# Attention phase: rescheduling the shared PSUM work uses across the sixteen steps, and moving the embedding-row split one turn earlier

A Trainium2 kernel in raw Bass, reviewed for correctness before it was run.

## The reference

~~~python
import numpy as np
import jax
import jax.numpy as jnp
def _softmax(x, axis=-1):
    return jax.nn.softmax(x, axis=axis)
def _gelu(x):
    return jax.nn.gelu(x, approximate=True)
def _silu(x):
    return jax.nn.silu(x)
def _sigmoid(x):
    return jax.nn.sigmoid(x)
def _layernorm(x, axis=-1, eps=1e-05):
    m = jnp.mean(x, axis=axis, keepdims=True)
    v = jnp.var(x, axis=axis, keepdims=True)
    return (x - m) / jnp.sqrt(v + eps)
def _scatter_add(tgt, idx, src, axis=0):
    return tgt.at[idx].add(src)
def _segment_sum(src, seg, n):
    return jax.ops.segment_sum(src, seg, n)
kernel_name = 'mk_lm_tower_d1_tok_ids2048_r4_9b2d18'
def setup_inputs(seed: int=0):
    np.random.seed(seed)
    _w = jnp.asarray
    def _rec_inputs():
        import jax
        import jax.numpy as jnp
        _rk = jax.random.key(seed)
        x = jax.random.randint(jax.random.fold_in(_rk, 1), (64, 128), 0, 127998, jnp.int32)
        return x
    x = _rec_inputs()
    def _L0_tok_setup():
        import jax, jax.numpy as jnp
        import numpy as np
        VOCAB, D_MODEL, RANK = (32000, 512, 16)
        B, S = (4, 1024)
        key = jax.random.key(seed)
        k1, k2, k3, k4 = jax.random.split(key, 4)
        x = jax.random.randint(k1, (B, S), 0, VOCAB, dtype=jnp.int64)
        base_weight = jax.random.normal(k2, (VOCAB, D_MODEL), dtype=jnp.float32) * 0.02
        lora_A = jax.random.normal(k3, (RANK, VOCAB), dtype=jnp.float32) * 0.02
        lora_B = jax.random.normal(k4, (D_MODEL, RANK), dtype=jnp.float32) * 0.02
        return {'x': x, 'base_weight': base_weight, 'lora_A': lora_A, 'lora_B': lora_B}
    _L0_tok_all = _L0_tok_setup()
    _L0_tok_in = {k: v for k, v in _L0_tok_all.items() if k in ('base_weight', 'lora_A', 'lora_B')}
    del _L0_tok_all
    def _L0_attn_setup():
        import jax, jax.numpy as jnp
        import numpy as np
        import math
        D_MODEL = 512
        N_HEADS = 16
        Q_PROJ = D_MODEL // 4
        KV_PROJ = D_MODEL // 4
        DH = D_MODEL // N_HEADS
        LN_EPS = 1e-05
        def _layernorm(x, gamma, beta):
            mu = jnp.mean(x, axis=-1, keepdims=True)
            var = jnp.var(x, axis=-1, keepdims=True)
            return (x - mu) * jax.lax.rsqrt(var + LN_EPS) * gamma + beta
        key = jax.random.key(seed)
        ks = jax.random.split(key, 7)
        B, S = (2, 512)
        x = jax.random.normal(ks[0], (B, S, D_MODEL), dtype=jnp.float32)
        W_dq = 0.01 * jax.random.normal(ks[1], (D_MODEL, Q_PROJ), dtype=jnp.float32)
        W_uq = 0.01 * jax.random.normal(ks[2], (Q_PROJ, D_MODEL), dtype=jnp.float32)
        W_dkv = 0.01 * jax.random.normal(ks[3], (D_MODEL, KV_PROJ), dtype=jnp.float32)
        W_ukv = 0.01 * jax.random.normal(ks[4], (KV_PROJ, 2 * D_MODEL), dtype=jnp.float32)
        W_o = 0.01 * jax.random.normal(ks[5], (D_MODEL, D_MODEL), dtype=jnp.float32)
        q_ln_g = jnp.ones((Q_PROJ,), jnp.float32)
        q_ln_b = jnp.zeros((Q_PROJ,), jnp.float32)
        kv_ln_g = jnp.ones((KV_PROJ,), jnp.float32)
        kv_ln_b = jnp.zeros((KV_PROJ,), jnp.float32)
        return {'x': x, 'W_dq': W_dq, 'W_uq': W_uq, 'q_ln_g': q_ln_g, 'q_ln_b': q_ln_b, 'W_dkv': W_dkv, 'W_ukv': W_ukv, 'kv_ln_g': kv_ln_g, 'kv_ln_b': kv_ln_b, 'W_o': W_o}
    _L0_attn_all = _L0_attn_setup()
    _L0_attn_in = {k: v for k, v in _L0_attn_all.items() if k in ('W_dq', 'W_uq', 'q_ln_g', 'q_ln_b', 'W_dkv', 'W_ukv', 'kv_ln_g', 'kv_ln_b', 'W_o')}
    del _L0_attn_all
    def _L0_ffn_setup():
        import jax, jax.numpy as jnp
        import numpy as np
        B, S, EMB = (4, 512, 512)
        LAT, HID = (128, 256)
        E, K = (16, 8)
        SCALE = 2.5
        def _w(key, shape, fan_in):
            return jax.random.normal(key, shape, jnp.float32) * fan_in ** (-0.5)
        def _sqrelu(x):
            return jnp.square(jax.nn.relu(x))
        key = jax.random.key(seed)
        ks = jax.random.split(key, 11)
        return {'x': jax.random.normal(ks[0], (B, S, EMB), jnp.float32), 'sw1': _w(ks[1], (HID, EMB), EMB), 'swg': _w(ks[2], (HID, EMB), EMB), 'sw2': _w(ks[3], (EMB, HID), HID), 'rw1': _w(ks[4], (E, HID, LAT), LAT), 'rwg': _w(ks[5], (E, HID, LAT), LAT), 'rw2': _w(ks[6], (E, LAT, HID), HID), 'Wg': _w(ks[7], (E, EMB), EMB), 'Wdown': _w(ks[8], (LAT, EMB), EMB), 'Wup': _w(ks[9], (EMB, LAT), LAT), 'biases': jnp.zeros((E,), jnp.float32)}
    _L0_ffn_all = _L0_ffn_setup()
    _L0_ffn_in = {k: v for k, v in _L0_ffn_all.items() if k in ('sw1', 'swg', 'sw2', 'rw1', 'rwg', 'rw2', 'Wg', 'Wdown', 'Wup', 'biases')}
    del _L0_ffn_all
    return {'x': x, 'L0_tok_base_weight': _L0_tok_in['base_weight'], 'L0_tok_lora_A': _L0_tok_in['lora_A'], 'L0_tok_lora_B': _L0_tok_in['lora_B'], 'L0_attn_W_dq': _L0_attn_in['W_dq'], 'L0_attn_W_uq': _L0_attn_in['W_uq'], 'L0_attn_q_ln_g': _L0_attn_in['q_ln_g'], 'L0_attn_q_ln_b': _L0_attn_in['q_ln_b'], 'L0_attn_W_dkv': _L0_attn_in['W_dkv'], 'L0_attn_W_ukv': _L0_attn_in['W_ukv'], 'L0_attn_kv_ln_g': _L0_attn_in['kv_ln_g'], 'L0_attn_kv_ln_b': _L0_attn_in['kv_ln_b'], 'L0_attn_W_o': _L0_attn_in['W_o'], 'L0_ffn_sw1': _L0_ffn_in['sw1'], 'L0_ffn_swg': _L0_ffn_in['swg'], 'L0_ffn_sw2': _L0_ffn_in['sw2'], 'L0_ffn_rw1': _L0_ffn_in['rw1'], 'L0_ffn_rwg': _L0_ffn_in['rwg'], 'L0_ffn_rw2': _L0_ffn_in['rw2'], 'L0_ffn_Wg': _L0_ffn_in['Wg'], 'L0_ffn_Wdown': _L0_ffn_in['Wdown'], 'L0_ffn_Wup': _L0_ffn_in['Wup'], 'L0_ffn_biases': _L0_ffn_in['biases']}
def reference(x, L0_tok_base_weight, L0_tok_lora_A, L0_tok_lora_B, L0_attn_W_dq, L0_attn_W_uq, L0_attn_q_ln_g, L0_attn_q_ln_b, L0_attn_W_dkv, L0_attn_W_ukv, L0_attn_kv_ln_g, L0_attn_kv_ln_b, L0_attn_W_o, L0_ffn_sw1, L0_ffn_swg, L0_ffn_sw2, L0_ffn_rw1, L0_ffn_rwg, L0_ffn_rw2, L0_ffn_Wg, L0_ffn_Wdown, L0_ffn_Wup, L0_ffn_biases):
    import jax
    import jax.numpy as jnp
    def _L0_tok_ref(x, base_weight, lora_A, lora_B):
        import jax, jax.numpy as jnp
        import numpy as np
        VOCAB, D_MODEL, RANK = (32000, 512, 16)
        B, S = (4, 1024)
        base_out = base_weight[x]
        ar = lora_A.T[x]
        lora_out = jnp.einsum('bsr,dr->bsd', ar, lora_B)
        return base_out + lora_out
    def _L0_attn_ref(x, W_dq, W_uq, q_ln_g, q_ln_b, W_dkv, W_ukv, kv_ln_g, kv_ln_b, W_o):
        import jax, jax.numpy as jnp
        import numpy as np
        import math
        D_MODEL = 512
        N_HEADS = 16
        Q_PROJ = D_MODEL // 4
        KV_PROJ = D_MODEL // 4
        DH = D_MODEL // N_HEADS
        LN_EPS = 1e-05
        def _layernorm(x, gamma, beta):
            mu = jnp.mean(x, axis=-1, keepdims=True)
            var = jnp.var(x, axis=-1, keepdims=True)
            return (x - mu) * jax.lax.rsqrt(var + LN_EPS) * gamma + beta
        B, S, D = x.shape
        H, dh = (N_HEADS, DH)
        cq = _layernorm(x @ W_dq, q_ln_g, q_ln_b)
        Q = cq @ W_uq
        ckv = _layernorm(x @ W_dkv, kv_ln_g, kv_ln_b)
        KV = ckv @ W_ukv
        K, V = (KV[..., :D], KV[..., D:])
        q = Q.reshape(B, S, H, dh).transpose(0, 2, 1, 3)
        k = K.reshape(B, S, H, dh).transpose(0, 2, 1, 3)
        v = V.reshape(B, S, H, dh).transpose(0, 2, 1, 3)
        scores = jnp.einsum('bhqd,bhkd->bhqk', q, k) / math.sqrt(float(dh))
        causal = jnp.tril(jnp.ones((S, S), dtype=bool))
        scores = jnp.where(causal, scores, -jnp.inf)
        attn = jax.nn.softmax(scores, axis=-1)
        o = jnp.einsum('bhqk,bhkd->bhqd', attn, v)
        o = o.transpose(0, 2, 1, 3).reshape(B, S, D)
        return o @ W_o.T
    def _L0_ffn_ref(x, sw1, swg, sw2, rw1, rwg, rw2, Wg, Wdown, Wup, biases):
        import jax, jax.numpy as jnp
        import numpy as np
        B, S, EMB = (4, 512, 512)
        LAT, HID = (128, 256)
        E, K = (16, 8)
        SCALE = 2.5
        def _w(key, shape, fan_in):
            return jax.random.normal(key, shape, jnp.float32) * fan_in ** (-0.5)
        def _sqrelu(x):
            return jnp.square(jax.nn.relu(x))
        b, s, d = x.shape
        x2 = x.reshape(-1, d)
        shared = x2 @ sw1.T * _sqrelu(x2 @ swg.T) @ sw2.T
        xl = x2 @ Wdown.T
        probas = jax.nn.sigmoid(x2 @ Wg.T)
        _, idx = jax.lax.top_k(probas + biases, K)
        p = jnp.take_along_axis(probas, idx, axis=-1)
        p = p / p.sum(-1, keepdims=True) * SCALE
        T = x2.shape[0]
        w_dense = jnp.zeros((T, E), x2.dtype).at[jnp.arange(T)[:, None], idx].add(p)
        acc = jnp.zeros_like(xl)
        for e in range(E):
            ye = xl @ rw1[e].T * _sqrelu(xl @ rwg[e].T) @ rw2[e].T
            acc = acc + w_dense[:, e:e + 1] * ye
        out = shared + acc @ Wup.T
        return out.reshape(b, s, d)
    h = _L0_tok_ref(x, L0_tok_base_weight, L0_tok_lora_A, L0_tok_lora_B)
    h = h + _L0_attn_ref(_layernorm(h, axis=-1), L0_attn_W_dq, L0_attn_W_uq, L0_attn_q_ln_g, L0_attn_q_ln_b, L0_attn_W_dkv, L0_attn_W_ukv, L0_attn_kv_ln_g, L0_attn_kv_ln_b, L0_attn_W_o)
    h = h + _L0_ffn_ref(_layernorm(h, axis=-1), L0_ffn_sw1, L0_ffn_swg, L0_ffn_sw2, L0_ffn_rw1, L0_ffn_rwg, L0_ffn_rw2, L0_ffn_Wg, L0_ffn_Wdown, L0_ffn_Wup, L0_ffn_biases)
    return h
_drawn_inputs = setup_inputs
def setup_inputs(seed=0):
    import zlib
    import numpy as np
    out = dict(_drawn_inputs(seed))
    spreads = {'L0_attn_q_ln_g': (1.0, 0.6),
     'L0_attn_q_ln_b': (0.0, 0.8),
     'L0_attn_kv_ln_g': (1.0, 0.2),
     'L0_attn_kv_ln_b': (0.0, 0.1),
     'L0_ffn_biases': (0.0, 0.1)}
    factors = {'L0_attn_W_dq': 3.629, 'L0_attn_W_uq': 3.798}
    for name, (base, spread) in spreads.items():
        noise = np.random.default_rng([zlib.crc32(name.encode()), seed]).standard_normal(out[name].shape)
        drawn = base * np.exp(spread * noise) if base else spread * noise
        out[name] = jnp.asarray(drawn.astype(out[name].dtype))
    for name, factor in factors.items():
        out[name] = (out[name] * factor).astype(out[name].dtype)
    return out
~~~

## The kernel before

This version passed the check below.

Parts that the change does not touch are left out, as marked.

~~~python
import concourse.bass as bass
from concourse import mybir
from contextlib import ExitStack
F32 = mybir.dt.float32
F32R = mybir.dt.float32r
BF16 = mybir.dt.bfloat16
I32 = mybir.dt.int32
ALU = mybir.AluOpType
ACT = mybir.ActivationFunctionType
AX = mybir.AxisListType
P = 128
D = 512
DC = D // P
VOCAB, RANK = 32000, 16
HEADS = 16
DH = D // HEADS
HPC = P // DH
SEQS = 64
TILES = 4
TOK = TILES * P
GROUPS = SEQS // TILES
EPS = 1e-5
RSQRT_MAGIC = 0x5F3759DF
NEWTON_OPS = 4 + 3 * 4
MASKED = -1e30
W_DQKV = 0
W_UQ = W_DQKV + DC * 256
W_UK = W_UQ + D
W_UV = W_UK + D
W_O = W_UV + D
W_ATTN = W_O + DC * D
W_PIECES = (slice(0, W_UQ), slice(W_UQ, W_O), slice(W_O, W_ATTN))
def at_least(engine, semaphore, value):
    if not (isinstance(value, int) and value <= 0):
        engine.wait_ge(semaphore, value)
def wait_alone(engine, semaphore, value, passed):
    if not (isinstance(value, int) and value <= 0):
        engine.wait_ge(semaphore, value)
        engine.sem_inc(passed, 1)
def rsqrt_seed(dve, step, base, var, v, nhalf, bits, y):
    dve.tensor_scalar(v, var, EPS, None, ALU.add).then_inc(step, 1)
    dve.tensor_scalar(nhalf, var, EPS, -0.5, ALU.add, ALU.mult).then_inc(step, 1)
    dve.wait_ge(step, base + 1)
    dve.tensor_scalar(bits, v.bitcast(I32), 1, None, ALU.logical_shift_right).then_inc(step, 1)
    dve.wait_ge(step, base + 3)
    dve.tensor_scalar(y.bitcast(I32), bits, -1, RSQRT_MAGIC, ALU.mult, ALU.add).then_inc(step, 1)
def rsqrt_steps(pool, step, base, nhalf, t, y, passed, steps=range(3)):
    for k in steps:
        pool.wait_ge(step, base + 4 + 4 * k)
        pool.tensor_tensor(t, nhalf, y, ALU.mult).then_inc(step, 1)
        pool.wait_ge(step, base + 5 + 4 * k)
        pool.tensor_tensor(t, t, y, ALU.mult).then_inc(step, 1)
        wait_alone(pool, step, base + 6 + 4 * k, passed)
        pool.tensor_scalar(t, t, 1.5, None, ALU.add).then_inc(step, 1)
        pool.wait_ge(step, base + 7 + 4 * k)
        pool.tensor_tensor(y, y, t, ALU.mult).then_inc(step, 1)
def shift_of(pool, done, count, mean, y, t, shift, passed):
    pool.tensor_tensor(t, mean, y, ALU.mult).then_inc(done, 1)
    wait_alone(pool, done, 2 * count + 1, passed)
    pool.tensor_scalar(shift, t, -1.0, None, ALU.mult).then_inc(done, 1)
SLOTS = TILES * DC
INV_LAG, NORM_LAG, T_LAG, PV_LAG = 1, 1, 2, 4
MIDWAY = {1: (("art", 1), ("h", 0), ("h", 1)), 2: (("h", 2), ("v", 0)), 3: (("h", 3), ("q", 2)),
          4: (("v", 2),), 5: (("v", 3),), 7: (("out", 0), ("xt", 3)), 8: (("out", 1),),
          9: (("out", 2),), 14: (("k", 0),)}
END = {0: (("k", 1), ("art", 0)), 1: (("q", 1),), 2: (("v", 1),), 3: (("k", 2),),
       5: (("xt", 0), ("xt", 1)), 6: (("xt", 2),), 7: (("wd", 0), ("wd", 1)),
       9: (("q", 3), ("k", 3)), 10: (("out", 3),), 11: (("ct", 0), ("ct", 1)), 15: (("q", 0),)}
FRONT = ("art", "h", "xt", "wd", "ct")
STATS_AT, NORM_AT, C_NORM_AT = (2, 3), 5, 10
O_HI_AT = {11: 0, 14: 1, 0: 2, 4: 3}
O_LO_AT = {11: 0, 15: 1, 1: 2, 4: 3}
GATHER_AT, RSTD_AT, C_RSTD_AT = 5, 4, 9
INVERT_FIRST = (2, 4, 5, 7, 8, 9, 10, 11, 12, 14, 15)
ON_DVE = (("art", 1), ("q", 0), ("v", 1), ("v", 3))
K_ON_DVE = (2, 3, 1, 2)
SOON, LATER = ("k", "h", "ct", "v", "q", "art", "xt", "wd"), ("out",)
DRAINS = 2
def is_turn(n, which):
    return isinstance(n, int) and n == which
def has_part(n, part, i):
    if part == "out":
        return not (is_turn(n, -1) or is_turn(n, 0))
    if part in FRONT or (part in "qk" and i == 0):
        return not (is_turn(n, GROUPS - 1) or is_turn(n, GROUPS))
    return not (is_turn(n, -1) or is_turn(n, GROUPS))
def uses_of(n):
    return [use for step in range(SLOTS) for use in MIDWAY.get(step, ()) + END.get(step, ())
            if has_part(n, *use)]
def place(n, part, i):
    k = uses_of(n).index((part, i))
    start, first = len(uses_of(-1)), len(uses_of(0))
    each = len(uses_of(1))
    if is_turn(n, -1):
        before = 0
    elif is_turn(n, 0):
        before = start // 2
    elif is_turn(n, GROUPS):
        before = (start + first + each * (GROUPS - 2) + len(uses_of(GROUPS - 1))) // 2
    else:
        before = (each // 2) * n + (start + first - each) // 2
    return k % 2, before + k // 2
def attention_phase(nc, table, tok, lora_b, w_attn, ln, h2):
    with ExitStack() as ctx:
        def sb(name, shape, dt):
            return ctx.enter_context(nc.sbuf_tensor(name, shape, dt))
        def pb(name, shape, dt):
            return ctx.enter_context(nc.psum_tensor(name, shape, dt))
        def sem(name):
            return ctx.enter_context(nc.semaphore(name))
        ident = sb("ident", [P, P], F32)
        ident_r = sb("ident_r", [P, P], F32R)
        ident_b = sb("ident_b", [P, P], BF16)
        mask = sb("mask", [P, HPC, P], BF16)
        gains = sb("gains", [P, 4], F32)
        w_hi = sb("w_hi", [P, W_ATTN], F32R)
        w_lo = sb("w_lo", [P, W_ATTN], F32R)
        lora_raw = sb("lora_raw", [3 * RANK, D], F32)
        lora_hi = sb("lora_hi", [3 * RANK, D], F32R)
        lora_lo = sb("lora_lo", [3 * RANK, D], F32R)
        tok_raw = sb("tok_raw", [P, SEQS], I32)
        tok_neg = sb("tok_neg", [P, SEQS], I32)
        tok_fix = sb("tok_fix", [P, SEQS], I32)
        tok_now = sb("tok_now", [P, TILES], I32)
        gath = sb("gath", [P, TILES, D + RANK], F32)
        ar = sb("ar", [P, TILES, P], F32R)
        arT = sb("arT", [3 * RANK, TOK], F32R)
        h = sb("h", [P, TILES, D], F32)
        res_next = sb("res_next", [P, TILES, D], F32)
        res = sb("res", [P, TILES, D], F32)
        stats = sb("stats", [P, TILES, 6], F32)
        moments = sb("moments", [P, TILES, 2], F32)
        cstats = sb("cstats", [P, 2 * TILES, 6], F32)
        cmoments = sb("cmoments", [P, 2 * TILES, 2], F32)
        nw = sb("nw", [P, 5, 2 * TILES], F32)
        xn = sb("xn", [P, TILES, D], F32)
        xT_hi = sb("xT_hi", [P, DC, TOK], F32R)
        xT_lo = sb("xT_lo", [P, DC, TOK], F32R)
        c = sb("c", [P, TILES, 256], F32)
        cT = sb("cT", [P, 2, TOK], F32)
        cT_hi = sb("cT_hi", [P, 2, TOK], F32R)
        cT_lo = sb("cT_lo", [P, 2, TOK], F32R)
        qT = sb("qT", [P, DC, TOK], F32)
        k_diag = sb("k_diag", [P, DC, TILES, HPC, P], F32)
        raw = k_diag[:, :, :, :, :].rearrange("p a b c d -> p (a b c d)")[:, 0:W_ATTN]
        v = sb("v", [P, TILES, D], F32)
        probs = sb("probs", [P, 4, HPC, P], F32)
        nmax = sb("nmax", [P, 4, HPC], F32)
        total = sb("total", [P, 4, HPC], F32)
        inv = sb("inv", [P, 4, HPC], F32)
        pT = sb("pT", [P, 2, HPC * P], F32)
        oT_hi = sb("oT_hi", [P, DC, TOK], F32R)
        oT_lo = sb("oT_lo", [P, DC, TOK], F32R)
        ps_s = pb("ps_s", [P, 2, HPC, P], F32)
        ps_t = pb("ps_t", [P, 2, HPC * P], F32)
        ps_o = pb("ps_o", [P, 2, TOK], F32)
        work = pb("work", [P, 2, 512], F32)
        loaded = sem("loaded")
        w_loaded = [sem(f"w_loaded{i}") for i in range(len(W_PIECES))]
        lora_loaded = sem("lora_loaded")
        tok_loaded = sem("tok_loaded")
        consts = sem("consts")
        ident_done = sem("ident_done")
        ident_conv = sem("ident_conv")
        w_hi_done = sem("w_hi_done")
        w_lo_done = sem("w_lo_done")
        k_zeroed = sem("k_zeroed")
        lora_split = sem("lora_split")
# ... lines 169 to 216 left out
        def slots_of(n):
            return range(0 if is_turn(n, -1) or is_turn(n, GROUPS) else SLOTS)
        def has_slot(n, slot):
            if slot < 0:
                return not (is_turn(n, -1) or is_turn(n, 0))
            return slot in slots_of(n)
        @block.sync
        def _(sp):
# ... lines 225 to 231 left out
            sp.dma_start(lora_hi[RANK:2 * RANK, :].bitcast(F32),
                         lora_lo[RANK:2 * RANK, :].bitcast(F32)).then_inc(lora_placed, 16)
            def turn(n):
                if has_part(n, "out", 0):
                    for t in range(TILES):
# ... lines 237 to 245 left out
                if has_part(n, "h", 0):
                    for t in range(TILES):
# ... lines 248 to 250 left out
                        sp.dma_start(res_next[:, t, :], h[:, t, :]).then_inc(res_kept[t], 16)
            turn(-1)
            turn(0)
            with sp.Fori(1, GROUPS - 1) as n:
                turn(n)
            turn(GROUPS - 1)
            turn(GROUPS)
            for t in range(TILES):
                sp.wait_ge(stored[t], 16 * GROUPS)
        @block.gpsimd
        def _(pool):
# ... lines 262 to 284 left out
            def normalise_probs(n, s):
                pool.wait_ge(inv_done, SLOTS * n + s + 1)
                pool.tensor_tensor(probs[:, s % 4, :, :], probs[:, s % 4, :, :],
                                   inv[:, s % 4, :].rearrange("p (h o) -> p h o", o=1).to_broadcast([P, HPC, P]),
                                   ALU.mult).then_inc(probs_done, 1)
            def turn(n):
                ahead = has_part(n, "h", 0)
                for step in range(SLOTS):
                    if has_slot(n, step - NORM_LAG):
                        normalise_probs(n, step - NORM_LAG)
                    if step == GATHER_AT and ahead and not is_turn(n, GROUPS - 2):
                        wait_gathered(n + 1)
                        drained(pool, n, "h", TILES - 1)
                        gather(n + 2)
                        if is_turn(n, -1):
                            pool.wait_ge(w_lo_done, len(W_PIECES))
                            pool.memset(k_diag[:, :, :, :, :], 0.0).then_inc(k_zeroed, 1)
                    if step == RSTD_AT and ahead:
                        newton_of(2 * NEWTON_OPS * (n + 1), TILES)
                    if step == C_RSTD_AT and ahead:
                        newton_of(2 * NEWTON_OPS * (n + 1) + NEWTON_OPS, 2 * TILES)
            gather(0)
            turn(-1)
            turn(0)
            with pool.Fori(1, GROUPS - 2) as n:
                turn(n)
            for n in range(GROUPS - 2, GROUPS + 1):
                turn(n)
        @block.tensor
        def _(pe):
# ... lines 315 to 323 left out
            def ar_turn(n, j):
                if j == 0:
                    pe.wait_ge(ar_split, 3 * (n + 2))
                bank = bank_of(n, "art", j)
                for t in (2 * j, 2 * j + 1):
                    mm = pe.transpose(bank[:, (t % 2) * P:(t % 2 + 1) * P].bitcast(F32R),
                                      ar[:, t, :], ident_r[:, :])
                return mm
            def embed(n, t):
                if t % 2 == 0:
                    drained(pe, n, "art", t // 2)
                return pe.matmul(bank_of(n, "h", t), arT[:, t * P:(t + 1) * P], lora_hi[:, :],
                                 start=True, stop=True)
            def x_turn(n, t):
                pe.wait_ge(xn_done, TILES * (n + 1) + t + 1)
                bank = bank_of(n, "xt", t)
                for m in range(DC):
                    mm = pe.transpose(bank[:, m * P:(m + 1) * P], xn[:, t, m * P:(m + 1) * P],
                                      ident[:, :])
                return mm
            def down(n, j):
                bank = bank_of(n, "wd", j)
                for t in (2 * j, 2 * j + 1):
                    drained(pe, n, "xt", t)
                    for m in range(DC):
                        mm = split_matmul(bank[:, (t % 2) * 256:(t % 2 + 1) * 256],
# ... lines 350 to 352 left out
            def c_turn(n, j):
                pe.wait_ge(c_done, n + 2)
                bank = bank_of(n, "ct", j)
                for t in range(TILES):
                    mm = pe.transpose(bank[:, t * P:(t + 1) * P], c[:, t, j * P:(j + 1) * P],
                                      ident[:, :])
                return mm
            def up(n, part, i):
                if i == 0 and part != "v":
                    drained(pe, n, "ct", int(part == "k"))
                if part == "v":
                    a, b = pair(cT_hi, cT_lo, 1, i * P, (i + 1) * P), wts(W_UV, D)
# ... lines 365 to 403 left out
            def work_on(n, uses):
                for part, i in uses:
                    if has_part(n, part, i):
                        empty(pe, n, part, i)
                        if part == "art":
                            mm = ar_turn(n, i)
                        elif part == "h":
                            mm = embed(n, i)
                        elif part == "xt":
                            mm = x_turn(n, i)
                        elif part == "wd":
                            mm = down(n, i)
                        elif part == "ct":
                            mm = c_turn(n, i)
                        elif part == "out":
# ... lines 419 to 421 left out
                        mm.then_inc(work_full[place(n, part, i)[0]], 1)
            def turn(n):
                for step in range(SLOTS):
                    if step > 0 and has_slot(n, step):
                        scores(n, step)
                    work_on(n, MIDWAY.get(step, ()))
                    if has_slot(n, step - T_LAG):
                        probs_turn(n, step - T_LAG)
                    if has_slot(n, step - PV_LAG):
                        heads_out(n, step - PV_LAG)
                    if step == 0 and has_slot(n, 0):
                        scores(n, 0)
                    work_on(n, END.get(step, ()))
            pe.wait_ge(ident_conv, 2)
            pe.wait_ge(lora_placed, 16)
            pe.wait_ge(w_lo_done, len(W_PIECES))
            turn(-1)
            turn(0)
            with pe.Fori(1, GROUPS - 1) as n:
                turn(n)
            turn(GROUPS - 1)
            turn(GROUPS)
        @block.scalar
        def _(act):
            def ar_copy(n, j):
                was_read(act.activation(arT[:, 2 * j * P:(2 * j + 2) * P],
                                        bank_of(n, "art", j)[0:3 * RANK, 0:2 * P], ACT.Copy), n, "art", j)
            def x_hi(n, t):
                act.activation(xT_hi[:, :, t * P:(t + 1) * P],
                               bank_of(n, "xt", t).rearrange("p (m k) -> p m k", m=DC),
                               ACT.Copy).then_inc(xT_hi_done, 1)
            def c_hi(n, j):
                if j == 0:
                    full(act, n, "ct", j)
                else:
                    act.wait_ge(cT_done, 2 * (n + 1) + 1)
                act.activation(cT_hi[:, j, :], bank_of(n, "ct", j), ACT.Identity,
                               scale=gains[:, 2 * j:2 * j + 1],
                               bias=gains[:, 2 * j + 1:2 * j + 2]).then_inc(cT_hi_done, 1)
            def c_copy(n, j):
                was_read(act.activation(c[:, 2 * j:2 * j + 2, :].rearrange("p t k -> p (t k)"),
                                        bank_of(n, "wd", j), ACT.Copy), n, "wd", j)
            def q_copy(n, i):
                was_read(act.activation(qT[:, i, :], bank_of(n, "q", i), ACT.Copy, scale=DH ** -0.5),
                         n, "q", i)
            def k_copy(n, i):
                if is_turn(n, -1):
                    act.wait_ge(k_zeroed, 1)
                for j in range(K_ON_DVE[i], HPC):
# ... lines 471 to 492 left out
            def read_work(n, uses):
                for part, i in uses:
                    if part == "ct" and has_part(n, part, i):
                        c_hi(n, i)
                    elif (has_part(n, part, i) and part in ("art", "xt", "wd", "q", "k", "v")
                          and (part, i) not in ON_DVE):
                        full(act, n, part, i)
                        if part == "art":
                            ar_copy(n, i)
                        elif part == "xt":
                            x_hi(n, i)
                        elif part == "wd":
                            c_copy(n, i)
                        elif part == "q":
# ... lines 507 to 509 left out
                        else:
                            v_copy(n, i)
            def turn(n):
                if not is_turn(n, -1):
                    read_work(n - 1, END[SLOTS - 1])
                for step in range(SLOTS):
                    if step > 0:
                        read_work(n, END.get(step - 1, ()))
                    if step in O_HI_AT and has_slot(n, 0 if O_HI_AT[step] < 2 else -1):
                        o_hi(n, O_HI_AT[step])
                    if has_slot(n, step):
                        exps(n, step)
                    read_work(n, MIDWAY.get(step, ()))
                    if has_slot(n, step - T_LAG):
                        pT_copy(n, step - T_LAG)
# ... lines 525 to 527 left out
            act.wait_ge(loaded, 16)
            turn(-1)
            turn(0)
            with act.Fori(1, GROUPS - 1) as n:
                turn(n)
            turn(GROUPS - 1)
            turn(GROUPS)
        @block.vector
        def _(dve):
            def split_ar(g):
                for t in range(TILES):
                    dve.wait_ge(gathered[t], 16 * (g + 1))
# ... lines 540 to 570 left out
            def x_lo(n, t):
                dve.wait_ge(xT_hi_done, TILES * (n + 1) + t + 1)
                was_read(dve.tensor_tensor(xT_lo[:, :, t * P:(t + 1) * P],
                                           bank_of(n, "xt", t).rearrange("p (m k) -> p m k", m=DC),
                                           xT_hi[:, :, t * P:(t + 1) * P].bitcast(F32),
                                           ALU.subtract), n, "xt", t)
            def c_moment(n, j):
                drained(dve, n, "wd", j)
                for i in range(4):
                    dve.bn_stats(cstats[:, 4 * j + i, :],
# ... lines 581 to 585 left out
                dve.wait_ge(newton, 2 * NEWTON_OPS * (n + 2))
                for a in range(2 * TILES):
                    part = c[:, a // 2, (a % 2) * P:(a % 2 + 1) * P]
                    op = dve.tensor_scalar(part, part, cmoments[:, a, 0:1], nw[:, 4, a:a + 1],
                                           ALU.subtract, ALU.mult)
                op.then_inc(c_done, 1)
            def c_gain(n, j):
                if j == 1:
                    full(dve, n, "ct", j)
                else:
                    dve.wait_ge(cT_hi_done, 2 * (n + 1) + 1)
                dve.tensor_scalar(cT[:, j, :], bank_of(n, "ct", j), gains[:, 2 * j:2 * j + 1],
                                  gains[:, 2 * j + 1:2 * j + 2], ALU.mult, ALU.add).then_inc(cT_done, 1)
            def c_lo(n, j):
                dve.wait_ge(cT_done, 2 * (n + 1) + 2)
                dve.wait_ge(cT_hi_done, 2 * (n + 1) + j + 1)
                was_read(dve.tensor_tensor(cT_lo[:, j, :], cT[:, j, :], cT_hi[:, j, :].bitcast(F32),
                                           ALU.subtract), n, "ct", j)
            def v_copy(n, t):
                was_read(dve.tensor_copy(v[:, t, :], bank_of(n, "v", t)), n, "v", t)
            def q_copy(n, i):
                was_read(dve.tensor_scalar(qT[:, i, :], bank_of(n, "q", i), DH ** -0.5, None, ALU.mult),
                         n, "q", i)
            def ar_copy(n, j):
                was_read(dve.tensor_copy(arT[:, 2 * j * P:(2 * j + 2) * P],
                                         bank_of(n, "art", j)[0:3 * RANK, 0:2 * P]), n, "art", j)
            def k_copy(n, i):
                full(dve, n, "k", i)
                if is_turn(n, -1):
                    dve.wait_ge(k_zeroed, 1)
                for j in range(K_ON_DVE[i]):
                    op = dve.tensor_copy(k_diag[j * DH:(j + 1) * DH, i, :, j, :],
                                         bank_of(n, "k", i)[j * DH:(j + 1) * DH, :].rearrange("p (t k) -> p t k", t=TILES))
                was_read(op, n, "k", i, 1)
            def add_out(n, t):
                dve.wait_ge(res_loaded[t], 16 * n)
                full(dve, n, "out", t)
                was_read(dve.tensor_tensor(res[:, t, :], res[:, t, :], bank_of(n, "out", t), ALU.add),
                         n, "out", t)
            def row_max(g, s):
                dve.wait_ge(scores_full, SLOTS * g + s + 1)
                dve.tensor_reduce(nmax[:, s % 4, :], ps_s[:, s % 2, :, :], AX.X, ALU.max,
                                  negate=True).then_inc(max_done, 1)
            def invert_total(n, s):
                dve.wait_ge(exp_done, SLOTS * n + s + 1)
                dve.reciprocal(inv[:, s % 4, :], total[:, s % 4, :]).then_inc(inv_done, 1)
            def o_lo(n, m):
                dve.wait_ge(oT_hi_done, DC * (n - (m >= 2)) + m + 1)
                dve.tensor_tensor(oT_lo[:, m, :], ps_o[:, m % 2, :], oT_hi[:, m, :].bitcast(F32),
                                  ALU.subtract).then_inc(oT_lo_done, 1)
            def read_work(n, uses, parts):
                for part, i in uses:
                    if has_part(n, part, i) and part in parts:
                        if part == "k":
                            k_copy(n, i)
                        elif part == "out":
                            add_out(n, i)
                        elif part == "h":
                            h_add(n, i)
                        elif (part, i) in ON_DVE:
                            full(dve, n, part, i)
                            if part == "v":
                                v_copy(n, i)
                            elif part == "q":
                                q_copy(n, i)
                            else:
                                ar_copy(n, i)
                        elif part == "xt":
                            x_lo(n, i)
                        elif part == "wd":
                            c_moment(n, i)
                            if i == 1:
                                c_seed(n + 1)
                        elif part == "ct":
                            c_gain(n, 1 - i)
            def turn(n):
                ahead = has_part(n, "h", 0)
                for step in range(SLOTS):
                    if step in INVERT_FIRST and has_slot(n, step - INV_LAG):
                        invert_total(n, step - INV_LAG)
                    if step > 0:
                        read_work(n, END.get(step - 1, ()), SOON)
                    elif not is_turn(n, -1):
                        read_work(n - 1, END[SLOTS - 1], SOON + LATER)
                    if has_slot(n, step):
                        row_max(n, step)
                    read_work(n, MIDWAY.get(step, ()), SOON + LATER)
                    read_work(n, END.get(step - 1, ()), LATER)
                    if ahead and step == C_NORM_AT:
                        c_norm(n)
                    if step not in INVERT_FIRST and has_slot(n, step - INV_LAG):
                        invert_total(n, step - INV_LAG)
                    if step in O_LO_AT and has_slot(n, 0 if O_LO_AT[step] < 2 else -1):
                        o_lo(n, O_LO_AT[step])
                    if ahead:
                        if step == 0:
                            split_ar(n + 1)
                        if step in STATS_AT:
                            h_stat(n, 2 * STATS_AT.index(step))
                            h_stat(n, 2 * STATS_AT.index(step) + 1)
                        if step == STATS_AT[1]:
                            h_moment(n + 1)
                            h_seed(n + 1)
                        if step == NORM_AT:
                            normalise(n + 1)
                        if ("ct", 0) in END.get(step - 1, ()):
                            c_lo(n, 0)
                            c_lo(n, 1)
            dve.memset(ar[:, :, :].bitcast(F32), 0.0).then_inc(ar_zeroed, 1)
            dve.wait_ge(tok_loaded, 16)
            dve.tensor_scalar(tok_neg[:, :], tok_raw[:, :], 0, VOCAB, ALU.is_lt, ALU.mult).then_inc(tok_step, 1)
            dve.wait_ge(tok_step, 1)
            dve.tensor_tensor(tok_fix[:, :], tok_raw[:, :], tok_neg[:, :], ALU.add).then_inc(tok_step, 1)
            dve.wait_ge(tok_step, 2)
            dve.tensor_scalar(tok_fix[:, :], tok_fix[:, :], 0, VOCAB - 1, ALU.max, ALU.min).then_inc(tok_step, 2)
            dve.wait_ge(ar_zeroed, 1)
            dve.wait_ge(lora_loaded, 48)
            dve.tensor_copy(lora_hi[:, :], lora_raw[:, :]).then_inc(lora_split, 1)
            dve.wait_ge(lora_split, 1)
            dve.tensor_tensor(lora_lo[:, :], lora_raw[:, :], lora_hi[:, :].bitcast(F32),
                              ALU.subtract).then_inc(lora_split, 1)
            dve.wait_ge(ident_done, 2)
            dve.tensor_copy(ident_r[:, :], ident[:, :]).then_inc(ident_conv, 1)
            dve.tensor_copy(ident_b[:, :], ident[:, :]).then_inc(ident_conv, 1)
            for i, cols in enumerate(W_PIECES):
                dve.wait_ge(w_hi_done, i + 1)
                dve.tensor_tensor(w_lo[:, cols], raw[:, cols], w_hi[:, cols].bitcast(F32),
                                  ALU.subtract).then_inc(w_lo_done, 1)
            dve.wait_ge(loaded, 16)
            turn(-1)
            turn(0)
            with dve.Fori(1, GROUPS - 1) as n:
                turn(n)
            turn(GROUPS - 1)
            turn(GROUPS)
LAT, HID, EXPERTS, TOP = 128, 256, 16, 8
HC = HID // P
ROUTE_SCALE = 2.5
TAKEN = -1e30
F_DOWN = 0
F_S1 = F_DOWN + DC * LAT
F_SG = F_S1 + DC * HID
F_S2 = F_SG + DC * HID
F_UP = F_S2 + HC * D
F_EXP = F_UP + D
E_COLS = 2 * HID + HC * LAT
W_FFN = F_EXP + EXPERTS * E_COLS
PIECE = 1024
PIECES = W_FFN // PIECE
EARLY_PIECES = PIECES // 2
V_XT, V_LOGITS, V_XL, V_LT, V_WT, V_OUT = 0, 4, 5, 6, 7, 8
TURN_USES = 12
FIRST_USES = 8
UNITS = 2 * EXPERTS
ALL_UNITS = UNITS + HC
Y_LAG = 3
F_STATS, F_MOMENTS, F_SEED, F_RSTD, F_SHIFT, F_XN, F_XT = (
    (3, 5, 7, 9), 10, 11, (12, 13, 14), 15, (17, 18, 19, 20), (20, 23, 26, 29))
F_SPLIT = range(2, 2 + 2 * (PIECES - EARLY_PIECES), 2)
def ffn_phase(nc, h2, w_ffn, w_gate, biases, w_rows, out):
    with ExitStack() as ctx:
        def sb(name, shape, dt):
            return ctx.enter_context(nc.sbuf_tensor(name, shape, dt))
        def pb(name, shape, dt):
            return ctx.enter_context(nc.psum_tensor(name, shape, dt))
        def sem(name):
            return ctx.enter_context(nc.semaphore(name))
        f_hi = sb("f_hi", [P, W_FFN], F32R)
        f_lo = sb("f_lo", [P, W_FFN], F32R)
        fident = sb("fident", [P, P], F32)
        gate_raw = sb("gate_raw", [P, DC, EXPERTS], F32)
        gate = sb("gate", [P, DC, P], F32R)
        bias = sb("bias", [P, EXPERTS], F32)
        x = sb("x", [P, TILES, D], F32)
        res = sb("fres", [P, TILES, D], F32)
        stats = sb("fstats", [P, TILES, 6], F32)
        moments = sb("fmoments", [P, TILES, 2], F32)
        nw = sb("fnw", [P, 5, TILES], F32)
        shift = sb("shift", [P, TILES], F32)
        xT_hi = sb("fxT_hi", [P, DC, TOK], F32R)
        xT_lo = sb("fxT_lo", [P, DC, TOK], F32R)
        xl_hi = sb("xl_hi", [P, TOK], F32R)
        xl_lo = sb("xl_lo", [P, TOK], F32R)
        sh_hi = sb("sh_hi", [P, HC, TOK], F32R)
        sh_lo = sb("sh_lo", [P, HC, TOK], F32R)
        square = sb("square", [P, 2, TOK], F32)
        t = sb("t", [P, 2, TOK], F32)
        t_hi = sb("t_hi", [P, 2, TOK], F32R)
        t_lo = sb("t_lo", [P, 2, TOK], F32R)
        acc_hi, acc_lo = t_hi[:, 0, :], t_lo[:, 0, :]
        logits = sb("logits", [2 * EXPERTS, TOK], F32)
        route = sb("route", [P, 6, TILES, EXPERTS], F32)
        top = sb("top", [P, TILES, TOP], F32)
        wsum = sb("wsum", [P, 2, TILES], F32)
        weights = sb("weights", [P, TILES, 2 * EXPERTS], F32)
        wT = sb("wT", [EXPERTS, TOK], F32)
        w_all = sb("w_all", [P, 2, TOK], F32)
        ps_g = pb("ps_g", [P, 2, TOK], F32)
        ps_u = pb("ps_u", [P, 2, TOK], F32)
        ps_y = pb("ps_y", [P, TOK], F32)
        work = pb("fwork", [P, 2, 512], F32)
        s_piece = [sem(f"piece{i}") for i in range(PIECES)]
        piece_hi = sem("piece_hi")
        piece_lo = sem("piece_lo")
        small_loaded = sem("small_loaded")
        f_zeroed = sem("f_zeroed")
        f_ident = sem("f_ident")
        small_step = sem("small_step")
        x_loaded = sem("x_loaded")
        fres_loaded = sem("fres_loaded")
        work_full = [sem(f"fwork_full{b}") for b in range(2)]
        work_free = [sem(f"fwork_free{b}") for b in range(2)]
        x_stats = sem("x_stats")
        x_moments = sem("x_moments")
        newton = sem("fnewton")
        pool_passed = sem("fpool_passed")
        shift_done = sem("shift_done")
        x_done = sem("x_done")
        xT_hi_done = sem("fxT_hi_done")
        xl_hi_done = sem("xl_hi_done")
        lt_done = sem("lt_done")
        sig_done = sem("sig_done")
        route_step = sem("route_step")
        g_full = sem("g_full")
        u_full = sem("u_full")
        relu_done = sem("relu_done")
        square_done = sem("square_done")
        t1_done = sem("t1_done")
        t_done = sem("t_done")
        t_hi_done = sem("t_hi_done")
# ... lines 816 to 825 left out
        ROUTE_OPS = 2 + 2 * TILES + 5
# ... lines 827 to 848 left out
        def _(sp):
# ... lines 850 to 853 left out
            def load_x(g, before):
                if before is not None:
                    wait_drained(front_half(before), V_XT + 2)
                    wait_drained(front_half(before), V_XT + 3)
# ... lines 858 to 886 left out
            def group(g, more):
                if more:
                    load_x(g + 1, g)
                first = isinstance(g, int) and g == 0
                if not first:
                    load_res(g)
                for e in range(2, EXPERTS):
# ... lines 894 to 904 left out
            group(0, True)
            with sp.Fori(1, GROUPS - 1) as g:
                group(g, True)
            group(GROUPS - 1, False)
            sp.wait_ge(out_stored, 16 * TILES * GROUPS)
        @block.gpsimd
        def _(pool):
# ... lines 912 to 922 left out
            group(0)
            with pool.Fori(1, GROUPS) as g:
                group(g)
        @block.tensor
        def _(pe):
# ... lines 928 to 1048 left out
            group(0, True)
            with pe.Fori(1, GROUPS - 1) as g:
                group(g, True)
            group(GROUPS - 1, False)
        @block.scalar
        def _(act):
# ... lines 1055 to 1090 left out
            def hidden_hi(g, j):
                n = ALL_UNITS * g + j
                if j < HC:
                    if not (isinstance(g, int) and g == 0):
                        full(act, out_half(g - 1), out_use(g - 1) + TILES - 1)
                    act.wait_ge(t1_done, n + 1)
# ... lines 1097 to 1156 left out
            group(0, True)
            with act.Fori(1, GROUPS - 1) as g:
                group(g, True)
            group(GROUPS - 1, False)
        @block.vector
        def _(dve):
# ... lines 1163 to 1309 left out
            group(0, True)
            with dve.Fori(1, GROUPS - 1) as g:
                group(g, True)
            group(GROUPS - 1, False)
_F = "L0_ffn_"
_A = "L0_attn_"
def _chunks(w):
    return w.reshape(w.shape[0] // P, P, w.shape[1]).transpose(1, 0, 2).reshape(P, -1)
def build(nc, table, tok, lora_b, w_attn, ln, w_ffn, w_gate, biases, out):
    h2 = nc.dram_tensor("h2", [GROUPS * TOK, D], F32, kind="Internal").ap()
    attention_phase(nc, table, tok, lora_b, w_attn, ln, h2)
    w_rows = nc.dram_tensor("w_rows", [GROUPS * EXPERTS, TOK], F32, kind="Internal").ap()
    ffn_phase(nc, h2, w_ffn, w_gate, biases, w_rows, out)
def kernel(**inputs):
    import numpy as np
    import concourse.bacc as bacc
    from concourse.bass_utils import run_bass_kernel_spmd
    a = {k: np.asarray(v) for k, v in inputs.items()}
# ... lines 1328 to 1346 left out
    for name, array in laid_out.items():
        array = np.ascontiguousarray(array)
        arrays["in_" + name] = array
        args.append(nc.dram_tensor("in_" + name, array.shape, mybir.dt.from_np(array.dtype),
                                   kind="ExternalInput").ap())
    out = nc.dram_tensor("out_0", (SEQS * P, D), F32, kind="ExternalOutput").ap()
# ... lines 1353 to 1356 left out
~~~

## The change

The change moves front work of the next group (LoRA transposes, embedding, layernorm) to earlier steps of each turn, and moves its statistics, Newton and gather steps to match. `split_ar` for group n+2 now runs at step 12 of turn n, so the transposes for the following group can start at step 0 without waiting for the split. Group 0 has no earlier turn, so turn -1 splits it itself. The vector loop stops at `GROUPS - 2`, so that the turn without a further split is unrolled with a Python integer.

~~~diff
--- before.py
+++ after.py
@@ -59,19 +59,19 @@
     wait_alone(pool, done, 2 * count + 1, passed)
     pool.tensor_scalar(shift, t, -1.0, None, ALU.mult).then_inc(done, 1)
 SLOTS = TILES * DC
 INV_LAG, NORM_LAG, T_LAG, PV_LAG = 1, 1, 2, 4
-MIDWAY = {1: (("art", 1), ("h", 0), ("h", 1)), 2: (("h", 2), ("v", 0)), 3: (("h", 3), ("q", 2)),
-          4: (("v", 2),), 5: (("v", 3),), 7: (("out", 0), ("xt", 3)), 8: (("out", 1),),
-          9: (("out", 2),), 14: (("k", 0),)}
-END = {0: (("k", 1), ("art", 0)), 1: (("q", 1),), 2: (("v", 1),), 3: (("k", 2),),
-       5: (("xt", 0), ("xt", 1)), 6: (("xt", 2),), 7: (("wd", 0), ("wd", 1)),
-       9: (("q", 3), ("k", 3)), 10: (("out", 3),), 11: (("ct", 0), ("ct", 1)), 15: (("q", 0),)}
+MIDWAY = {0: (("art", 0), ("art", 1)), 1: (("h", 1),), 2: (("v", 0), ("h", 3)), 3: (("q", 2),),
+          4: (("v", 2),), 5: (("v", 3),), 6: (("xt", 0), ("xt", 1)), 7: (("out", 1),),
+          9: (("out", 2),), 10: (("k", 3),), 14: (("k", 0),)}
+END = {0: (("k", 1), ("h", 0)), 1: (("q", 1), ("h", 2)), 2: (("v", 1),), 3: (("k", 2),),
+       5: (("out", 0),), 6: (("xt", 2), ("xt", 3)), 7: (("wd", 0),), 8: (("wd", 1),),
+       9: (("q", 3),), 10: (("out", 3),), 12: (("ct", 0), ("ct", 1)), 15: (("q", 0),)}
 FRONT = ("art", "h", "xt", "wd", "ct")
-STATS_AT, NORM_AT, C_NORM_AT = (2, 3), 5, 10
+STATS_AT, NORM_AT, C_NORM_AT, SPLIT_AT = (1, 2), 4, 11, 12
 O_HI_AT = {11: 0, 14: 1, 0: 2, 4: 3}
 O_LO_AT = {11: 0, 15: 1, 1: 2, 4: 3}
-GATHER_AT, RSTD_AT, C_RSTD_AT = 5, 4, 9
+GATHER_AT, RSTD_AT, C_RSTD_AT = 4, 3, 10
 INVERT_FIRST = (2, 4, 5, 7, 8, 9, 10, 11, 12, 14, 15)
 ON_DVE = (("art", 1), ("q", 0), ("v", 1), ("v", 3))
 K_ON_DVE = (2, 3, 1, 2)
 SOON, LATER = ("k", "h", "ct", "v", "q", "art", "xt", "wd"), ("out",)
@@ -677,10 +677,12 @@
                         invert_total(n, step - INV_LAG)
                     if step in O_LO_AT and has_slot(n, 0 if O_LO_AT[step] < 2 else -1):
                         o_lo(n, O_LO_AT[step])
                     if ahead:
-                        if step == 0:
-                            split_ar(n + 1)
+                        if step == 0 and is_turn(n, -1):
+                            split_ar(0)
+                        if step == SPLIT_AT and not is_turn(n, GROUPS - 2):
+                            split_ar(n + 2)
                         if step in STATS_AT:
                             h_stat(n, 2 * STATS_AT.index(step))
                             h_stat(n, 2 * STATS_AT.index(step) + 1)
                         if step == STATS_AT[1]:
@@ -713,12 +715,12 @@
                                   ALU.subtract).then_inc(w_lo_done, 1)
             dve.wait_ge(loaded, 16)
             turn(-1)
             turn(0)
-            with dve.Fori(1, GROUPS - 1) as n:
+            with dve.Fori(1, GROUPS - 2) as n:
                 turn(n)
-            turn(GROUPS - 1)
-            turn(GROUPS)
+            for n in range(GROUPS - 2, GROUPS + 1):
+                turn(n)
 LAT, HID, EXPERTS, TOP = 128, 256, 16, 8
 HC = HID // P
 ROUTE_SCALE = 2.5
 TAKEN = -1e30
~~~

## The check

The check is the build for the chip, then a run in the instruction-level simulator with its race detector on. The run must end, and the outputs must be finite and agree with the reference within bounds. The ways it can end:

A. it passes
B. a data race: two accesses to the same memory (SBUF, PSUM or DRAM) that nothing orders, a PSUM bank conflict among them
C. a semaphore race: a wait that different increments can meet, or an increment or clear that is not ordered with a wait and can change what the wait sees
D. deadlock or hang: instructions wait on each other for ever, whether the build finds the cycle, the simulator stops, or the run times out
E. NaN or inf turns up in an output or on the way
F. wrong values: finite, but they differ from the reference by more than the check allows
G. a read of memory that was never written or still holds another tile's data, or an access out of bounds
H. the build refuses the kernel: no space, an operand or instruction that the hardware rules do not allow, or a check of the builder such as low-precision accumulation
I. the chip stops the program with an error

## The review, before the run

**Tables.** Every use appears exactly once: art 2, h 4, xt 4, wd 2, ct 2, and four each of k, q, v and out. That is 30 in a full turn, 16 in turn -1, 26 in turn 0, 14 in turn 15 and 4 in turn 16. All counts are even. `place` gives `before` = 0, 8, then 15n + 6, which is 21 = (16 + 26)/2 at n = 1, so the half alternation and counts hold.

**Split and gather counts.** Gathers are 0, then n+2 for n = -1..13, sixteen in all. Splits are group 0 in turn -1, then n+2 for n = -1..13, also sixteen. The vector loop covers 1..13 and turns 14..16 are Python integers, so `is_turn(n, GROUPS - 2)` works there. Safe.

**Reuse of `ar` and `gath`.** `split_ar(n + 2)` at step 12 follows the DVE's `full` on ("art", 1) at step 0 of that turn, so PE has finished reading `ar`. Pool overwrites `gath` only after `drained(pool, n, "h", TILES - 1)`, which depends on the earlier split through art and h. Safe.

**Statistics chain.** h0 and h1 are added by step 1, h2 and h3 by step 2, matching `STATS_AT`. Pool's Newton at 3 precedes normalise at 4. `c_seed` falls at step 9, Pool at 10, `c_norm` at 11 and ct at END 12. Safe in order.

**Start of turn -1 (least trusted).** `MIDWAY[0]` is now `(("art", 0), ("art", 1))`. At n = -1, step 0, PE enters `ar_turn(-1, 0)` and executes `pe.wait_ge(ar_split, 3 * (n + 2))`, so it waits for 3. Those increments belong to the split of group 0.

The DVE prologue contains no split. In `turn(-1)`, step 0, the DVE first reaches `read_work(n, MIDWAY.get(step, ()), SOON + LATER)`. `has_part(-1, "art", 1)` is true and ("art", 1) is in `ON_DVE`, so it runs `full(dve, n, part, i)` and waits for PE's transposes of ("art", 1).

Only further down the same step body stands `if step == 0 and is_turn(n, -1): split_ar(0)`. PE waits for `ar_split`, which DVE has yet to raise. DVE waits for `work_full`, which PE has yet to raise. ACT also waits, for ("art", 0). Nothing shown runs `split_ar` earlier on DVE, so the cycle cannot break.

Before the change ("art", 0) was in END 0 and ("art", 1) in MIDWAY 1. DVE therefore read the latter at step 1, after the split at the bottom of step 0.

**A second cycle, at turn 1.** `END[5]` is out0 and `MIDWAY[6]` is xt0, xt1. In a full turn these are uses 14, 15 and 16, so xt1 needs the half that out0 occupies, and PE must wait in `empty` until out0 is read. "out" is in `LATER`, so at step 6 DVE runs the MIDWAY reads first.

`x_lo(n, 1)` waits on `xT_hi_done`, which needs ACT to read xt1, which needs PE to write it. `add_out(n, 0)` comes after that on DVE. This would hang the first turn that has both out and xt, even if turn -1 were repaired. The other END out, out3 at step 10, is safe because MIDWAY 11 is empty.

**Other letters.** Numerics, shapes, dtypes and allocations are unchanged. The omitted helpers (`empty`, `full`, `drained`) could hide a detail, but the first cycle needs only that `full` waits for PE and that `split_ar` raises `ar_split`. The prologue before the stop is unchanged, so an earlier race is unlikely.

Chances: A 2%, B 1%, C 1%, D 94%, E 0.5%, F 0.5%, G 0.5%, H 0.5%, I 0%.

Forecast: D

## The result

The version deadlocked.

~~~text
DeadlockException: Deadlock detected!
simulate(): machine quiescent with 15 timeline(s) still parked — deadlock:
  core 0 I-2323: parked on SemWait { wait: SyncWait { sync_type: semaphore, id: 122, ant_name: Some("work_full0"), wait_mode: sem_ge_imm, wait_value: Some(1), wait_reg: None }, receive_overhead_ns: 4 }
  core 0 I-3011: parked on SemWait { wait: SyncWait { sync_type: semaphore, id: 123, ant_name: Some("work_full1"), wait_mode: sem_ge_imm, wait_value: Some(1), wait_reg: None }, receive_overhead_ns: 11 }
  core 0 I-307: parked on SemWait { wait: SyncWait { sync_type: semaphore, id: 128, ant_name: Some("newton"), wait_mode: sem_ge_imm, wait_value: Some(4), wait_reg: None }, receive_overhead_ns: 35 }
  core 0 I-309: parked on DeviceAcquire { device: Engine { engine: Pool, component: WAIT_STAGE }, role: OTHER, parts: DeviceParts { mask: 65535, mode: 0 } }
  core 0 I-311: parked on DeviceAcquire { device: Engine { engine: Pool, component: WAIT_STAGE }, role: OTHER, parts: DeviceParts { mask: 65535, mode: 0 } }
  core 0 I-63: parked on SemWait { wait: SyncWait { sync_type: semaphore, id: 124, ant_name: Some("work_free0"), wait_mode: sem_ge_imm, wait_value: Some(4), wait_reg: None }, receive_overhead_ns: 0 }
  core 0 I-827: parked on DeviceAcquire { device: Engine { engine: PE, component: WAIT_STAGE }, role: OTHER, parts: DeviceParts { mask: 65535, mode: 0 } }
  core 0 I-827: parked on SemWait { wait: SyncWait { sync_type: semaphore, id: 121, ant_name: Some("ar_split"), wait_mode: sem_ge_imm, wait_value: Some(3), wait_reg: None }, receive_overhead_ns: 29 }
  core 0 I-828: parked on DeviceAcquire { device: Engine { engine: PE, component: WAIT_STAGE }, role: OTHER, parts: DeviceParts { mask: 65535, mode: 0 } }
  core 0 I-829: parked on DeviceAcquire { device: Engine { engine: PE, component: WAIT_STAGE }, role: OTHER, parts: DeviceParts { mask: 65535, mode: 0 } }
  core 0 I-830: parked on DeviceAcquire { device: Engine { engine: PE, component: WAIT_STAGE }, role: OTHER, parts: DeviceParts { mask: 65535, mode: 0 } }
  core 0 I-832: parked on DeviceAcquire { device: Engine { engine: PE, component: WAIT_STAGE }, role: OTHER, parts: DeviceParts { mask: 65535, mode: 0 } }
  Core 0: DVE waits for PE, PE waits for DVE.
  The program has branches, so an instruction said to be still to come may never run.
  Core 0: DVE is stuck at I-3011 (EventSemaphore, just before kernel.py:610): work_full1 (Sem123) is 0 and must be >= 1. PE I-830 (Matmult, kernel.py:329) would add 1, but comes 3 instructions after I-827, where PE is stuck; 44 more instructions would add to it.
[cut]
~~~

## The repair

A later version passed the same check. Against the failing version:

~~~diff
--- before.py
+++ after.py
@@ -663,29 +663,27 @@
                 for step in range(SLOTS):
                     if step in INVERT_FIRST and has_slot(n, step - INV_LAG):
                         invert_total(n, step - INV_LAG)
                     if step > 0:
                         read_work(n, END.get(step - 1, ()), SOON)
                     elif not is_turn(n, -1):
                         read_work(n - 1, END[SLOTS - 1], SOON + LATER)
                     if has_slot(n, step):
                         row_max(n, step)
+                    read_work(n, END.get(step - 1, ()), LATER)
                     read_work(n, MIDWAY.get(step, ()), SOON + LATER)
-                    read_work(n, END.get(step - 1, ()), LATER)
                     if ahead and step == C_NORM_AT:
                         c_norm(n)
                     if step not in INVERT_FIRST and has_slot(n, step - INV_LAG):
                         invert_total(n, step - INV_LAG)
                     if step in O_LO_AT and has_slot(n, 0 if O_LO_AT[step] < 2 else -1):
                         o_lo(n, O_LO_AT[step])
                     if ahead:
-                        if step == 0 and is_turn(n, -1):
-                            split_ar(0)
                         if step == SPLIT_AT and not is_turn(n, GROUPS - 2):
                             split_ar(n + 2)
                         if step in STATS_AT:
                             h_stat(n, 2 * STATS_AT.index(step))
                             h_stat(n, 2 * STATS_AT.index(step) + 1)
                         if step == STATS_AT[1]:
                             h_moment(n + 1)
                             h_seed(n + 1)
                         if step == NORM_AT:
@@ -708,18 +706,19 @@
                               ALU.subtract).then_inc(lora_split, 1)
             dve.wait_ge(ident_done, 2)
             dve.tensor_copy(ident_r[:, :], ident[:, :]).then_inc(ident_conv, 1)
             dve.tensor_copy(ident_b[:, :], ident[:, :]).then_inc(ident_conv, 1)
             for i, cols in enumerate(W_PIECES):
                 dve.wait_ge(w_hi_done, i + 1)
                 dve.tensor_tensor(w_lo[:, cols], raw[:, cols], w_hi[:, cols].bitcast(F32),
                                   ALU.subtract).then_inc(w_lo_done, 1)
             dve.wait_ge(loaded, 16)
+            split_ar(0)
             turn(-1)
             turn(0)
             with dve.Fori(1, GROUPS - 2) as n:
                 turn(n)
             for n in range(GROUPS - 2, GROUPS + 1):
                 turn(n)
 LAT, HID, EXPERTS, TOP = 128, 256, 16, 8
 HC = HID // P
 ROUTE_SCALE = 2.5
~~~

## Which parts matter

Each of these was run through the same check:

- only the part of the repair at lines 672 to 673 (from `read_work(n, MIDWAY.get(step, ()), SOON + LATER)`) of the failing version: deadlocked, as before
- only the part of the repair at lines 681 to 682 (from `if step == 0 and is_turn(n, -1):`) of the failing version: deadlocked, as before
- only the part of the repair at lines 717 to 717 (from `turn(-1)`) of the failing version: failed with a data race ("RaceCondition: Single-core race (core 0) / READ(ar) without proper synchronization with prior op WRITE(ar) which is DVE instruction #16, but this READ is only synchronized with DVE instructions through #14. / Prior Instruction I-3025 : DVE TensorCopy wait:S[gathered3]>=16 out=[dt.float32r@ar_set:[[512, 128], [128, 4], [1, 16]]] in=[dt.float32@gath_set+512:[[2112, 128], [528, 4], [1, 16]]]  update:S[ar_split]++1")
- the repair without its part at lines 672 to 673 (from `read_work(n, MIDWAY.get(step, ()), SOON + LATER)`) of the failing version: deadlocked, as before
- the repair without its part at lines 681 to 682 (from `if step == 0 and is_turn(n, -1):`) of the failing version: failed with a data race ("RaceCondition: Single-core race (core 0) / READ(ar) without proper synchronization with prior op WRITE(ar) which is DVE instruction #16, but this READ is only synchronized with DVE instructions through #14. / Prior Instruction I-3025 : DVE TensorCopy wait:S[gathered3]>=16 out=[dt.float32r@ar_set:[[512, 128], [128, 4], [1, 16]]] in=[dt.float32@gath_set+512:[[2112, 128], [528, 4], [1, 16]]]  update:S[ar_split]++1")
- the repair without its part at lines 717 to 717 (from `turn(-1)`) of the failing version: deadlocked, as before

## Why

**The fault.** In turn -1, DVE must read a bank that PE cannot write until DVE has split `ar`, and DVE reaches the read first.

Code order on DVE, step 0 of `turn(-1)`: first `read_work(n, MIDWAY.get(step, ()), SOON + LATER)`, further down `if step == 0 and is_turn(n, -1): split_ar(0)`. The new table has `MIDWAY = {0: (("art", 0), ("art", 1))`, and ("art", 1) is in `ON_DVE`. So DVE executes `full(dve, n, part, i)` before the split.

Code order on PE: in `ar_turn(-1, 0)`, `pe.wait_ge(ar_split, 3 * (n + 2))` stands before all four transposes. At n = -1 it asks for 3.

DVE therefore waits for PE's transposes, and PE waits for the split below DVE's wait. In turn -1, ("art", 0) and ("art", 1) are uses 0 and 1, one in each half. The tool agrees: I-827 is parked on `ar_split` >= 3, DVE's I-3011 on `work_full1` >= 1, and I-830 would raise `work_full1` three instructions after I-827. I-2323, on `work_full0` >= 1, fits ACT's read of ("art", 0). The `newton` wait for 4 is Pool's first Newton wait of turn -1, with base 0; it only follows from the stall.

Before the change, ("art", 0) stood in END 0 and ("art", 1) in MIDWAY 1. DVE read the latter at step 1, after the split at the bottom of step 0.

**The repair of this cycle.** `split_ar(0)` before `turn(-1)` raises `ar_split` before DVE can wait on `work_full1`. It cures the cycle; without it the run still deadlocks. Deleting the old call without adding the new one leaves group 0 with no split and also deadlocks.

The deletion is needed as well: both runs that kept two `split_ar(0)` calls reported a race on `ar`. Counting DVE's instructions from one without its waits, the prologue has 11; three per split, taken from the 3 per group in PE's wait, gives 12 to 14; the ("art", 1) copy is 15; the second split starts at 16. That matches "instruction #16" and "through #14". The body of `split_ar` is left out and the message does not name the reader, so whether that is the second split's own later operation is an inference. The extra three increments would also bring `ar_split` to 6, the value PE's turn 0 waits for, before group 1's split, so that wait would no longer show that group 1 is split, by arithmetic (not run to that point).

**The second cycle.** The swap of the two `read_work` lines is also required: with the other two parts and without it, the run deadlocks. In a full turn, out0, xt0 and xt1 are uses 14, 15 and 16, so out0 and xt1 share a half.

In the old code order at step 6, DVE does the MIDWAY read of xt1 first and out0, from END 5, after it. `x_lo(n, 1)` waits for `xT_hi_done`, raised by ACT after PE fills xt1. PE's `empty` for xt1 follows out0 in the use order and needs out0 read. So DVE waits through ACT and PE for its own later `add_out`.

Turn 1 is the first with both parts. Reading END's LATER uses first breaks this. It changes nothing at step 11, since MIDWAY 11 is empty.

**Not settled.** The trace of the run without the swap is not printed, so the cycle there comes from the code. The swap alone does not help, because turn -1 stops first. Nothing shown gives the rescheduled version's speed.

## On a chip

It would hang on a chip too, because the two engines wait on semaphores that only the other can raise, and the order of the waits is fixed in the code. The Trainium skill, "Debugging Trainium Hangs", names an unsatisfiable set of semaphore waits as a cause of kernel hangs; no chip run is shown.

## The review in hindsight

The review was right on the letter, the place and the mechanism. The deciding step was comparing two positions in DVE's step body: the ("art", 1) read in `read_work(n, MIDWAY.get(step, ()), SOON + LATER)`, and "Only further down the same step body stands `if step == 0 and is_turn(n, -1): split_ar(0)`". The semaphores it predicted, `ar_split` at 3 and `work_full`, are those in the tool's message.

It also found the out0/xt1 cycle by numbering the uses of a full turn and looking at which half each takes. The run of the repair without the swap deadlocked, which supports that cycle, though its trace is not printed. The review called END 10's out3 safe because MIDWAY 11 is empty, and the repaired order changes nothing there.

No flaw in its reasoning bears on the result.

## What to carry to other kernels

When a table of work moves a read to an earlier step, list each engine's waits and increments in code order within that step and check the first turn by itself, where the prologue has to supply what an earlier turn normally would. When two uses share a bank, check that the engine draining the first does so before it waits for anything that needs the second. When a producer call is moved, move it rather than add it: here a duplicate `split_ar(0)` turned the deadlock into a race.
